# A change to a kernel

A Trainium2 kernel in Tile. Each change is traced through the code before it is run; then its result is given, and at the end why.

## The inputs

From the reference program:

~~~python
kernel_name = 'mk_hybrid_d1_jaxref_r4_ed8cb4'
~~~

The reference program's inputs, by name, type and shape:

~~~text
L0_attn_a_u: float32 [2, 2048, 256]
L0_attn_a_W_in: float32 [1288, 256]
L0_attn_a_conv_w: float32 [768, 4]
L0_attn_a_conv_b: float32 [768]
L0_attn_a_dt_bias: float32 [8]
L0_attn_a_A_log: float32 [8]
L0_attn_a_D: float32 [8]
L0_attn_a_norm_w: float32 [512]
L0_attn_a_W_out: float32 [256, 512]
L0_attn_b_w_qkv: float32 [3072, 256]
L0_attn_b_w_out: float32 [256, 1024]
L0_attn_b_ln_w: float32 [256]
L0_attn_b_ln_b: float32 [256]
L0_ffn_Wr: float32 [8, 256]
L0_ffn_br: float32 [8]
L0_ffn_Wl1: float32 [8, 256, 1024]
L0_ffn_bl1: float32 [8, 1024]
L0_ffn_Wl2: float32 [8, 512, 256]
L0_ffn_bl2: float32 [8, 256]
L0_ffn_biases_N: float32 [8]
~~~

## The kernel

This version passes the check below. Parts that the changes do not touch are left out, as marked.

~~~python
from contextlib import ExitStack
import concourse.bass as bass
import concourse.tile as tile
from concourse import mybir
from concourse.masks import make_identity
from concourse._compat import with_exitstack
F32 = mybir.dt.float32
AF = mybir.ActivationFunctionType
ALU = mybir.AluOpType
AX = mybir.AxisListType
P = 128
DM = 256
KD = DM // P
NB, L = 2, 2048
GT = 4
TG = GT * P
NS = L // TG
EPS = 1e-5
DI = 512
NH, HD = 8, 64
DS = 128
NC = (DI + 2 * DS) // P
KC = 4
AH, AD = 16, 64
AW = AH * AD
NA = AW // P
NE, FH = 8, 512
NHT = FH // P
NT = NB * L
TT = 2 * P
NPT = 2 * NT // TT
NHF = NE - 1
NTT = NPT + NHF
I32 = mybir.dt.int32
# ... lines 35 to 59 left out
):
    nc = tc.nc
    const = ctx.enter_context(tc.tile_pool(name="const", bufs=1))
    xpool = ctx.enter_context(tc.tile_pool(name="x", bufs=1))
    rt1 = ctx.enter_context(tc.tile_pool(name="rt1", bufs=1))
    rt2 = ctx.enter_context(tc.tile_pool(name="rt2", bufs=2))
    fe = ctx.enter_context(tc.tile_pool(name="fe", bufs=2))
    ctx.enter_context(tc.manual_schedule(engines={mybir.EngineType.SP}))
    lnp = ctx.enter_context(tc.tile_pool(name="ln", bufs=2))
    ps = ctx.enter_context(tc.tile_pool(name="ps", bufs=2, space=bass.MemoryType.PSUM))
    def bank(tag, name):
        return ps.tile([P, 512], F32, tag=tag, name=name)
    order = [(b, s) for s in range(NS) for b in range(NB)]
    xg = {}
    def flat(ap):
        return ap.rearrange("b l d -> (b l) d")
    def x_rows(ap, b, s):
        r = b * L + s * TG
        return ap[r : r + TG, :].rearrange("(t p) d -> p t d", p=P)
    def o_rows(ap, b, s):
        r = order.index((b, s)) * TG
        return ap[r : r + TG, :].rearrange("(t p) d -> p t d", p=P)
    def load_x(b, s, rows, more=None):
        n = (s * NB + b) % (6 if more else 4)
        pool = xpool if n < 4 else more
        xg[b, s] = pool.tile([P, GT, DM], F32, tag=f"x{n}", name=f"x{b}{s}", bufs=1)
        nc.sync.dma_start(xg[b, s], rows)
    ident = const.tile([P, P], F32, name="ident")
    make_identity(nc, ident)
    ones = const.tile([P, P], F32, name="ones")
    nc.gpsimd.memset(ones, 1.0)
    tri = const.tile([P, P], F32, name="tri")
# ... lines 92 to 94 left out
    low = const.tile([P, P], F32, name="low")
# ... lines 96 to 98 left out
    mid = const.tile([P, P], F32, name="mid")
    nc.vector.tensor_scalar(mid, tri, tri[:, P // 2 - 1 : P // 2], None, ALU.subtract)
    before = const.tile([P, NE, NE], F32, name="before")
# ... lines 102 to 104 left out
        pattern=[[1, NE], [-1, NE]],
        compare_op=ALU.is_gt,
        fill=0.0,
        base=0,
        channel_multiplier=0,
    )
    mhalf = const.tile([P, GT], F32, name="mhalf")
    nc.gpsimd.memset(mhalf, -0.5)
    load_x(*order[0], x_rows(flat(u), *order[0]))
    ssm_w = tc.tile_pool(name="ssm_w", bufs=1)
    ssm_wp = ssm_w.__enter__()
    w_in_sb = ssm_wp.tile([P, KD, w_in.shape[1]], F32, name="w_in_sb")
    nc.sync.dma_start(w_in_sb, w_in.rearrange("(k p) e -> p k e", p=P))
    def load_const(name, shape, src):
        t = const.tile(shape, F32, name=name)
        nc.sync.dma_start(t, src)
        return t
# ... lines 122 to 129 left out
    w_out_sb = ssm_wp.tile([P, DI // P, DM], F32, name="w_out_sb")
# ... lines 131 to 136 left out
    def count(name, shape, pattern, base=0, mult=0):
        t = const.tile(shape, F32, name=name)
        nc.gpsimd.iota(t, pattern, base=base, channel_multiplier=mult, allow_small_or_imprecise_dtypes=True)
        return t
    region = count("region", [P, NE], [[NT, NE]], base=-1)
    token = const.tile([P, NT // P], I32, name="token")
    nc.gpsimd.iota(token, [[P, NT // P]], base=0, channel_multiplier=1)
    nth = count("nth", [P, NTT], [[1, NTT]])
    steps = count("steps", [P, NT // P], [[P, NT // P]])
    expert = count("expert", [P, NE], [[1, NE]])
    fulls = count("fulls", [P, NT // TT - 1], [[TT, NT // TT - 1]], base=TT - 1)
    nr = (NE * NT + TT) // P
    lane = fe.tile([P, nr], I32, tag="xT", name="lane")
    nc.gpsimd.iota(lane, [[1, nr]], base=0, channel_multiplier=nr)
    nc.vector.tensor_scalar(lane, lane, TT - 1, None, ALU.bitwise_and)
    empty = fe.tile([P, nr, 2], F32, tag="gT", name="empty", bufs=1)
    nc.gpsimd.memset(empty, 0.0)
    nc.vector.tensor_scalar(lane, lane, NT, None, ALU.bitwise_or)
    nc.vector.tensor_copy(empty[:, :, 0].bitcast(I32), lane)
    zero = fe.tile([P, 2, DM], F32, tag="y", name="zero")
    nc.gpsimd.memset(zero, 0.0)
    class Aside:
        def __init__(self):
            self.waiting = []
        def add(self, steps):
            self.waiting.append(steps)
        def step(self, n=1):
            while n and self.waiting:
                try:
                    next(self.waiting[0])
                    n -= 1
                except StopIteration:
                    self.waiting.pop(0)
        def rest(self):
            while self.waiting:
                self.step()
    aside = Aside()
    def layernorm(x, name):
        st = lnp.tile([P, GT, 6], F32, tag="st", name=f"st_{name}")
        mv = lnp.tile([P, GT, 2], F32, tag="mv", name=f"mv_{name}")
        for t in range(GT):
            nc.vector.bn_stats(st[:, t, :], x[:, t, :])
            nc.vector.bn_aggr(mv[:, t, :], st[:, t, :])
        yield
        rs = lnp.tile([P, GT], F32, tag="rs", name=f"rs_{name}")
        nc.vector.tensor_scalar(rs, mv[:, :, 1], EPS, None, ALU.add)
        nc.gpsimd.tensor_tensor(rs, rs, mhalf, ALU.pow)
        yield
        xn = lnp.tile([P, GT, DM], F32, tag="xn", name=f"xn_{name}")
        for t in range(GT):
            nc.vector.tensor_scalar(
                xn[:, t, :], x[:, t, :], mv[:, t, 0:1], rs[:, t : t + 1], ALU.subtract, ALU.mult
            )
        return xn
    def transpose_group(dst, xn, name, scale=None, bias=None):
        for k in range(KD):
            pt = bank("T", f"pt_{name}_{k}")
            for t in range(GT):
                nc.tensor.transpose(pt[:, t * P : (t + 1) * P], xn[:, t, k * P : (k + 1) * P], ident)
            if scale is None:
                nc.scalar.copy(dst[:, k, :], pt)
            else:
                nc.scalar.activation(
                    dst[:, k, :], pt, AF.Identity, bias=bias[:, k : k + 1], scale=scale[:, k : k + 1]
                )
    def apart(i, group, reason):
        tc.declare_no_dep(i.ins, group=group, reason=reason)
        tc.add_to_no_dep_group(group, i.ins)
    class Experts:
        def __init__(self, name, acc):
            self.name, self.acc = name, acc
            self.seq, self.ts, self.tabs, self.next = [], {}, {}, [0, 0, 0]
            self.table = tc.dram_tile([(NE * NT + TT), 2], F32, name=f"table_{name}")
            self.xnd = tc.dram_tile([NT + TT, DM], F32, name=f"xnd_{name}")
            nc.sync.dma_start(self.table.rearrange("(p r) c -> p r c", p=P), empty)
            for to in (self.xnd, acc):
                nc.sync.dma_start(to[NT:, :].rearrange("(h p) d -> p h d", p=P), zero)
            self.off = rt2.tile([P, NE], F32, tag=f"off{name}", name=f"off0_{name}")
            nc.gpsimd.tensor_copy(self.off, region)
            self.pay = const.tile([P, NT // P, 2, 2], F32, name=f"pay_{name}")
            nc.gpsimd.tensor_copy(
                self.pay[:, :, :, 0].bitcast(I32), token.unsqueeze(2).to_broadcast([P, NT // P, 2])
            )
            self.taken = rt2.tile([P, NE], F32, tag=f"taken{name}", name=f"taken_{name}")
            nc.gpsimd.memset(self.taken, 0.0)
        def prepare(self, b, s, tag):
            name = self.name
            nm = f"{name}{b}{s}"
            x = xg[b, s]
            nc.sync.dma_start(o_rows(self.acc, b, s), x)
            xn = yield from layernorm(x, nm)
            nc.sync.dma_start(o_rows(self.xnd, b, s), xn)
            yield
            xT = rt2.tile([P, KD, TG], F32, tag="rxT", name=f"rxT_{nm}", bufs=1)
            transpose_group(xT, xn, nm)
            pr = bank(tag, f"pr_{nm}")
            for t in range(GT):
                for k in range(KD):
# ... lines 235 to 243 left out
            sc = rt2.tile(gn, F32, tag="sc", name=f"sc_{nm}")
# ... lines 245 to 250 left out
            se = rt2.tile(gn, F32, tag="se", name=f"se_{nm}")
            nc.vector.tensor_tensor(se, sc, bias_sb.unsqueeze(1).to_broadcast(gn), ALU.add)
            gt = rt2.tile(gnn, F32, tag="gt", name=f"gt_{nm}")
            eq = rt2.tile(gnn, F32, tag="eq", name=f"eq_{nm}", bufs=1)
# ... lines 255 to 260 left out
            sel = rt2.tile(gn, F32, tag="sel", name=f"sel_{nm}")
# ... lines 262 to 269 left out
            offs = rt2.tile(gn, F32, tag="offs", name=f"offs_{nm}")
            nc.vector.tensor_copy(offs[:, 0, :], self.off)
            for t in range(GT):
                if t + 1 < GT:
                    to = offs[:, t + 1, :]
                else:
                    self.off = to = rt2.tile([P, NE], F32, tag=f"off{name}", name=f"off_{nm}")
                nc.vector.tensor_tensor(to, offs[:, t, :], pk[:, n + t * NE : n + (t + 1) * NE], ALU.add)
            slot = rt2.tile(gn, F32, tag="slot", name=f"slot_{nm}")
            nc.vector.tensor_tensor(slot, offs, pk[:, 0:n].rearrange("p (t n) -> p t n", t=GT), ALU.add)
            nc.vector.tensor_tensor(slot, slot, sel, ALU.mult)
            hi = rt2.tile([P, GT], F32, tag="hi", name=f"hi_{nm}")
            lo = rt2.tile([P, GT], F32, tag="lo", name=f"lo_{nm}")
            nc.vector.tensor_reduce(hi, slot, AX.X, ALU.max)
            nc.vector.tensor_reduce(lo, slot, AX.X, ALU.add)
            at = rt2.tile([P, GT, 2], I32, tag="at", name=f"at_{nm}")
            nc.vector.tensor_tensor(at[:, :, 0], lo, hi, ALU.subtract)
            nc.vector.tensor_copy(at[:, :, 1], hi)
            yield
            mx = rt2.tile([P, GT], F32, tag="mx", name=f"mx_{nm}")
# ... lines 290 to 292 left out
            w = rt2.tile(gn, F32, tag="w", name=f"w_{nm}")
# ... lines 294 to 300 left out
            nc.vector.tensor_tensor(slot, slot, w, ALU.mult)
            nc.vector.tensor_reduce(pay[:, :, 1, 1], slot, AX.X, ALU.add)
            nc.vector.tensor_tensor(w, w, slot, ALU.subtract)
            nc.vector.tensor_reduce(pay[:, :, 0, 1], w, AX.X, ALU.add)
            return pay, at, self.off
        def enter(self, pay, at, off):
            for t in range(GT):
                for c in range(2):
                    i = nc.gpsimd.indirect_dma_start(
                        out=self.table,
                        out_offset=bass.IndirectOffsetOnAxis(ap=at[:, t, c : c + 1], axis=0),
                        in_=pay[:, t, c, :],
                        in_offset=None,
                    )
                    apart(i, f"table_{self.name}", "slots differ")
                    tc.declare_no_dep(i.ins, group=f"rows_{self.name}", reason="slots of full tiles are taken")
                yield
        def plan_early(self, groups, last, off):
            m = last - len(self.seq)
            full = (2 * groups * TG - NE * (TT - 1) + TT - 1) // TT
            assert last <= full and 0 < m <= 16
            name = f"{self.name}e{last}"
            def small(tag, shape):
                return rt1.tile([P, *shape], F32, tag=f"{tag}e", name=f"{tag}_{name}")
            cnt = small("cnt", [NE])
            nc.vector.tensor_tensor(cnt, off, region, ALU.subtract)
            nf = NT // TT - 1
            over = small("over", [NE, nf])
            nc.vector.tensor_tensor(
                over,
                cnt.unsqueeze(2).to_broadcast([P, NE, nf]),
                fulls.unsqueeze(1).to_broadcast([P, NE, nf]),
                ALU.is_gt,
            )
            left = small("left", [NE])
            nc.vector.tensor_reduce(left, over, AX.X, ALU.add)
            nc.vector.tensor_tensor(left, left, self.taken, ALU.subtract)
            cm = small("cm", [NE, NE])
            nc.vector.tensor_tensor(cm, before, left.unsqueeze(1).to_broadcast([P, NE, NE]), ALU.mult)
            ahead = small("ahead", [NE])
            nc.vector.tensor_reduce(ahead, cm, AX.X, ALU.add)
            cum = small("cum", [NE])
            nc.vector.tensor_tensor(cum, ahead, left, ALU.add)
            tn = [P, m, NE]
            past = small("past", [16, NE])[:, :m, :]
            nc.vector.tensor_tensor(
                past,
                nth[:, :m].unsqueeze(2).to_broadcast(tn),
                cum.unsqueeze(1).to_broadcast(tn),
                ALU.is_ge,
            )
            e = small("e", [16])[:, :m]
            nc.vector.tensor_reduce(e, past, AX.X, ALU.add)
            nc.vector.tensor_tensor(
                past, e.unsqueeze(2).to_broadcast(tn), expert.unsqueeze(1).to_broadcast(tn), ALU.is_equal
            )
            move = small("move", [NE])
            nc.vector.tensor_tensor(move, self.taken, ahead, ALU.subtract)
            nc.vector.tensor_tensor(past, past, move.unsqueeze(1).to_broadcast(tn), ALU.mult)
            row = small("row", [16])[:, :m]
            nc.vector.tensor_reduce(row, past, AX.X, ALU.add)
            nc.vector.tensor_tensor(row, row, nth[:, :m], ALU.add)
            nc.vector.tensor_scalar(row, row, float(TT), None, ALU.mult)
            nc.vector.scalar_tensor_tensor(row, e, float(NT), row, ALU.mult, ALU.add)
            plan_i = rt2.tile([P, 2, 16], I32, tag="plane", name=f"plan_{name}")
            nc.vector.tensor_copy(plan_i[:, 0, :m], e)
            nc.vector.tensor_copy(plan_i[:, 1, :m], row)
            nc.vector.tensor_scalar(ahead, ahead, -1.0, float(m), ALU.mult, ALU.add)
            nc.vector.tensor_scalar(ahead, ahead, 0.0, None, ALU.max)
            nc.vector.tensor_tensor(ahead, ahead, left, ALU.min)
            taken = rt2.tile([P, NE], F32, tag=f"taken{self.name}", name=f"taken_{name}")
            nc.vector.tensor_tensor(taken, self.taken, ahead, ALU.add)
            self.taken = taken
            self.seq += [(f"{self.name}e{len(self.seq) + i}", 2, plan_i, i, groups * TG) for i in range(m)]
            self.fetch(self.next[1] + 2, 0)
        def plan(self):
            name = self.name
            NPT = 2 * NT // TT - len(self.seq)
            NTT = NPT + NHF
            cnt = rt1.tile([P, NE], F32, tag="cnt", name=f"cnt_{name}")
            nc.vector.tensor_tensor(cnt, self.off, region, ALU.subtract)
            nk = NT // P
            over = rt1.tile([P, NE, nk], F32, tag="over", name=f"over_{name}")
# ... lines 384 to 389 left out
            def small(tag, shape):
                return rt1.tile([P, *shape], F32, tag=tag, name=f"{tag}_{name}")
# ... lines 392 to 396 left out
            nc.vector.tensor_tensor(left, two, self.taken, ALU.subtract)
            def sums(tag, of):
                cm = small(f"cm{tag}", [NE, NE])
                nc.vector.tensor_tensor(cm, before, of.unsqueeze(1).to_broadcast([P, NE, NE]), ALU.mult)
                cum = small(f"cum{tag}", [NE])
                nc.vector.tensor_reduce(cum, cm, AX.X, ALU.add)
                nc.vector.tensor_tensor(cum, cum, of, ALU.add)
                return cum
# ... lines 405 to 435 left out
            tn = [P, NTT, NE]
            def place(tag, at, cum, of):
                past = small("past", [NTT, NE])
                nc.vector.tensor_tensor(
                    past, at.unsqueeze(2).to_broadcast(tn), cum.unsqueeze(1).to_broadcast(tn), ALU.is_ge
                )
                e = small(f"e{tag}", [NTT])
                nc.vector.tensor_reduce(e, past, AX.X, ALU.add)
                nc.vector.tensor_tensor(past, past, of.unsqueeze(1).to_broadcast(tn), ALU.mult)
                n = small(f"n{tag}", [NTT])
                nc.vector.tensor_reduce(n, past, AX.X, ALU.add)
                return e, n, past
# ... lines 448 to 471 left out
            plan_i = rt1.tile([P, 2, NTT], I32, tag="plan", name=f"plan_{name}")
# ... lines 473 to 481 left out
        def tile(self, i, shape, tag, dtype=F32, bufs=2):
            nm, _, _, _, early = self.seq[i]
            pool = fe if early or i % 2 else self.f2
            return pool.tile(shape, dtype, tag=tag, name=f"{tag}_{nm}", bufs=bufs)
        def rows(self, i):
            nm, nh, plan_i, j, _ = self.seq[i]
            r = nc.sync.value_load(plan_i[0:1, 1, j : j + 1], min_val=0, max_val=NE * NT)
            tab = fe.tile([P, 2, 2], F32, tag="tab", name=f"tab_{nm}", bufs=28)
            i_ = nc.sync.dma_start(
                tab[:, :nh, :], self.table[bass.ds(r, nh * P), :].rearrange("(h p) c -> p h c", p=P)
            )
            if self.seq[i][4]:
                tc.add_to_no_dep_group(f"rows_{self.name}", i_.ins)
            self.tabs[i] = tab
        def load(self, i):
# ... lines 497 to 499 left out
            w1 = self.tile(i, [P, KD, 2 * FH], "w1")
            nc.sync.dma_start(w1, wl1[one].rearrange("n (k p) f -> p (n k) f", p=P))
            w2 = self.tile(i, [P, NHT, DM], "w2")
            nc.sync.dma_start(w2, wl2[one].rearrange("n (k p) d -> p (n k) d", p=P))
            b1 = fe.tile([P, 2 * NHT], F32, tag="b1", name=f"b1_{nm}", bufs=4)
            nc.sync.dma_start(b1, bl1[:, one, :].rearrange("p n j -> p (n j)"))
            b2 = self.tile(i, [P, DM], "b2")
# ... lines 507 to 509 left out
            xs = self.tile(i, [P, 2, DM], "xs")
            self.ts[i] = dict(nm=nm, nh=nh, tab=tab, w1=w1, w2=w2, b1=b1, b2=b2, ids=ids, xs=xs)
        def gather(self, i, h):
            t = self.ts.get(i)
            if t is not None and h < t["nh"]:
                nc.gpsimd.indirect_dma_start(
                    out=t["xs"][:, h, :],
                    out_offset=None,
                    in_=self.xnd[: self.seq[i][4] or NT + TT, :],
                    in_offset=bass.IndirectOffsetOnAxis(ap=t["ids"][:, h, 0:1], axis=0),
                )
        def fetch(self, tables, tiles, gather=True):
            while self.next[0] < min(tables, len(self.seq)):
                self.rows(self.next[0])
                self.next[0] += 1
            while self.next[1] < min(tiles, len(self.seq)):
                self.load(self.next[1])
                self.next[1] += 1
                if gather:
                    for h in range(2):
                        self.gather(self.next[1] - 1, h)
        def turn(self, i):
            t = self.ts[i]
            nm, nh = t["nm"], t["nh"]
            n = nh * P
            pt = bank("B" if self.seq[i][4] else "T", f"pxs_{nm}")
            for k in range(KD):
                for h in range(nh):
                    nc.tensor.transpose(
                        pt[:, k * n + h * P : k * n + (h + 1) * P], t["xs"][:, h, k * P : (k + 1) * P], ident
                    )
            xT = fe.tile([P, KD * TT], F32, tag="xT", name=f"xT_{nm}")
            nc.scalar.copy(xT[:, : KD * n], pt[:, : KD * n])
            t["xT"] = xT[:, : KD * n].rearrange("p (k t) -> p k t", k=KD)
        def up_part(self, t, i, tag):
            nm = t["nm"]
            n = t["nh"] * P
            p = bank(tag, f"pab_{nm}_{i}")
            for q, c in ((0, i), (1, NHT + i)):
                for k in range(KD):
                    nc.tensor.matmul(
                        p[:, q * n : (q + 1) * n],
                        t["w1"][:, k, c * P : (c + 1) * P],
                        t["xT"][:, k, :],
                        start=(k == 0),
                        stop=(k == KD - 1),
                    )
            sa = fe.tile([P, TT], F32, tag="sa", name=f"sa_{nm}_{i}", bufs=3)
            nc.scalar.activation(sa[:, :n], p[:, 0:n], AF.Silu, bias=t["b1"][:, i : i + 1])
            nc.vector.scalar_tensor_tensor(
                t["gT"][:, i, :n], p[:, n : 2 * n], t["b1"][:, NHT + i : NHT + i + 1], sa[:, :n], ALU.add, ALU.mult
            )
        def up(self, i):
            t = self.ts[i]
            nm = t["nm"]
            pool = fe if i % 2 else self.f2
            t["gT"] = pool.tile([P, NHT, TT], F32, tag="gT", name=f"gT_{nm}", bufs=1)
            if t["nh"] == 2:
                for j in range(NHT):
                    self.up_part(t, j, "AB"[j % 2])
                return
            for q in range(2):
                p = bank("AB"[q], f"pab_{nm}_{q}")
                for k in range(KD):
                    nc.tensor.matmul(
                        p,
                        t["xT"][:, k, :],
                        t["w1"][:, k, q * FH : (q + 1) * FH],
                        start=(k == 0),
                        stop=(k == KD - 1),
                    )
                u = self.f2.tile([P, FH], F32, tag=f"u{q}", name=f"u{q}_{nm}", bufs=1)
                if q:
                    nc.vector.tensor_copy(u, p)
                else:
                    nc.scalar.copy(u, p)
                t["u", q] = u
        def fold(self, i):
            t = self.ts[i]
            nm = t["nm"]
            if t["nh"] == 2:
                return
            ps2 = []
            for q in range(2):
                p = bank("AB"[q], f"put_{nm}_{q}")
                for j in range(NHT):
                    nc.tensor.transpose(p[:, j * P : (j + 1) * P], t["u", q][:, j * P : (j + 1) * P], ident)
                ps2.append(p)
            sa = self.f2.tile([P, FH], F32, tag="sh", name=f"sh_{nm}", bufs=1)
            for j in range(NHT):
                c = slice(j * P, (j + 1) * P)
                nc.scalar.activation(sa[:, c], ps2[0][:, c], AF.Silu, bias=t["b1"][:, j : j + 1])
                nc.vector.scalar_tensor_tensor(
                    t["gT"][:, j, :P], ps2[1][:, c], t["b1"][:, NHT + j : NHT + j + 1], sa[:, c], ALU.add, ALU.mult
                )
        def down(self, i, tag, then):
            t = self.ts.pop(i)
            nm, nh = t["nm"], t["nh"]
            po = bank(tag, f"pf_{nm}")
            for h in range(nh):
                for j in range(NHT):
                    nc.tensor.matmul(
                        po[:, h * DM : (h + 1) * DM],
                        t["gT"][:, j, h * P : (h + 1) * P],
                        t["w2"][:, j, :],
                        start=(j == 0),
                        stop=(j == NHT - 1),
                    )
            y = self.tile(i, [P, 2, DM], "y")
            by = fe.tile([P, 2, DM], F32, tag="by", name=f"by_{nm}", bufs=1)
            for h in range(nh):
                g = t["tab"][:, h, 1:2]
                nc.scalar.mul(by[:, h, :], t["b2"], g)
                nc.vector.scalar_tensor_tensor(
                    y[:, h, :], po[:, h * DM : (h + 1) * DM], g, by[:, h, :], ALU.mult, ALU.add
                )
            for h in range(nh):
                n = self.seq[then][1] if then in self.ts else 0
                if n == 2 or n and h:
                    self.gather(then, h if n == 2 else 0)
                elif h:
                    nc.gpsimd.memset(fe.tile([P, 1], F32, tag="sep", name=f"sep_{nm}"), 0.0)
                j = nc.gpsimd.indirect_dma_start(
                    out=self.acc[: self.seq[i][4] or NT + TT, :],
                    out_offset=bass.IndirectOffsetOnAxis(ap=t["ids"][:, h, 0:1], axis=0),
                    in_=y[:, h, :],
                    in_offset=None,
                    compute_op=ALU.add,
                )
                apart(j, f"add_{nm}", "tokens differ")
            if nh == 1 and then in self.ts:
                self.gather(then, self.seq[then][1] - 1)
        def early(self, ready):
            i = 0
            while True:
# ... lines 645 to 655 left out
                t["gT"] = fe.tile([P, NHT, TT], F32, tag="gT", name=f"gT_{t['nm']}", bufs=1)
# ... lines 657 to 663 left out
        def run(self):
            ahead = 3
            first = next(i for i, t in enumerate(self.seq) if not t[4])
            n = len(self.seq)
            with (
                tc.tile_pool(name=f"f2{self.name}", bufs=2) as self.f2,
                tc.manual_schedule(
                    engines={mybir.EngineType.Pool, mybir.EngineType.Activation, mybir.EngineType.DVE}
                ),
            ):
                self.fetch(first + ahead + 1, first + ahead)
                self.turn(first)
                for i in range(first, n):
                    self.fetch(i + ahead + 2, i + ahead + 1, gather=False)
                    self.up(i)
                    if i + 1 < n:
                        self.turn(i + 1)
                    if i > first:
                        self.down(i - 1, "C", i + ahead)
                    else:
                        for h in range(2):
                            self.gather(i + ahead, h)
                    self.fold(i)
                    if i == first + 2:
                        yield
                self.down(n - 1, "C", None)
    ffn = Experts("f", tc.dram_tile([NT + TT, DM], F32, name="resid"))
    last = Experts("g", tc.dram_tile([NT + TT, DM], F32, name="final"))
    with tc.tile_pool(name="ssm1", bufs=1) as s1, tc.tile_pool(name="ssm2", bufs=2) as s2:
        aneg = s1.tile([P, NH], F32, name="aneg")
# ... lines 694 to 701 left out
        for b in range(NB):
            tails[b] = s1.tile([P, NC, KC - 1], F32, tag=f"tail{b}", name=f"tail{b}")
            nc.gpsimd.memset(tails[b], 0.0)
            state[b] = s1.tile([P, DI], F32, tag=f"h{b}", name=f"h{b}")
            nc.gpsimd.memset(state[b], 0.0)
        ZX = DI + NC * P
        def project(b, s):
# ... lines 709 to 711 left out
            xT = s2.tile([P, KD, TG], F32, tag="xT", name=f"xT_{nm}")
# ... lines 713 to 724 left out
            v = s2.tile([P, GT, NH], F32, tag="v", name=f"v_{nm}")
# ... lines 726 to 731 left out
            e = s2.tile([P, GT, NH], F32, tag="e", name=f"e_{nm}")
            nc.vector.scalar_tensor_tensor(e, v, -1.0, v, ALU.mult, ALU.max)
            nc.scalar.activation(e, e, AF.Exp, scale=-1.0)
            r = s2.tile([P, GT, NH], F32, tag="r", name=f"r_{nm}")
# ... lines 736 to 738 left out
            q = s2.tile([P, GT, NH], F32, tag="q", name=f"q_{nm}")
            nc.vector.tensor_tensor(q, r, r, ALU.mult)
            g = s2.tile([P, GT, NH], F32, tag="g", name=f"g_{nm}")
# ... lines 742 to 745 left out
            dt = s2.tile([P, GT, NH], F32, tag="dt", name=f"dt_{nm}")
            nc.vector.tensor_scalar(dt, v, 0.0, None, ALU.max)
            nc.vector.scalar_tensor_tensor(dt, g, 2.0, dt, ALU.mult, ALU.add)
            da = s2.tile([P, GT, NH], F32, tag="da", name=f"da_{nm}")
# ... lines 750 to 759 left out
            row = s2.tile([n, P], F32, tag="row", name=f"row_{nm}")
            nc.scalar.copy(row, pe[0:n, P : 2 * P])
            nc.sync.dma_start(sums[b, s], row)
            cum = s2.tile([P, GT, NH], F32, tag="cum", name=f"cum_{nm}")
            nc.scalar.copy(cum.rearrange("p t h -> p (t h)"), pe[:, 3 * n : 4 * n])
            dec = s2.tile([P, 3, GT, NH], F32, tag="dec", name=f"dec_{nm}")
            nc.scalar.activation(dec.rearrange("p j t h -> p (j t h)"), pe[:, 0 : 3 * n], AF.Exp)
            yield
            pre = s1.tile([P, NC, KC - 1 + TG], F32, tag="pre", name=f"pre_{nm}")
            xc = s2.tile([P, NC, TG], F32, tag="xc", name=f"xc_{nm}")
# ... lines 770 to 801 left out
        def spread(b, s, t):
            lb = s2.tile([P, NH, P], F32, tag="lb", name=f"lb_{b}{s}{t}")
            nc.sync.dma_start(
                lb.rearrange("p h i -> p (h i)"),
                sums[b, s][t * NH : (t + 1) * NH, :].rearrange("h i -> (h i)").partition_broadcast(P),
            )
            return lb
        def chunk_front(b, s, t, g, lb):
# ... lines 810 to 815 left out
            sz = s2.tile([P, DI], F32, tag="sz", name=f"sz_{nm}")
            nc.scalar.activation(sz, pz, AF.Silu)
            lt = s2.tile([P, NH, P], F32, tag="lt", name=f"lt_{nm}", bufs=3)
# ... lines 819 to 827 left out
            dtx = s2.tile([P, DI], F32, tag="dtx", name=f"dtx_{nm}")
            dtxh = dtx.rearrange("p (h d) -> p h d", h=NH)
            nc.vector.tensor_tensor(dtxh, pxh, g["dt"][:, t, :].unsqueeze(2).to_broadcast(per_head), ALU.mult)
            xd = s2.tile([P, DI], F32, tag="xd", name=f"xd_{nm}")
# ... lines 832 to 837 left out
            bt = s2.tile([P, P], F32, tag="bt", name=f"bt_{nm}")
            nc.scalar.copy(bt, pb[:, 0:P])
            gm = s2.tile([P, P], F32, tag="gm", name=f"gm_{nm}")
            nc.vector.tensor_tensor(gm, pb[:, P : 2 * P], tri, ALU.mult)
            wx = s2.tile([P, DI], F32, tag="wx", name=f"wx_{nm}")
# ... lines 843 to 850 left out
        def chunk_back(b, s, t, g, f):
# ... lines 852 to 857 left out
            y = s2.tile([P, DI], F32, tag="y", name=f"y_{nm}", bufs=3)
# ... lines 859 to 882 left out
        def chunk_out(b, s, t, y):
            nm = f"{b}{s}{t}"
            yt = s2.tile([P, DI], F32, tag="yt", name=f"yt_{nm}")
            ss = s2.tile([P, 1], F32, tag="ss", name=f"ss_{nm}")
# ... lines 887 to 910 left out
        done, routed, between = None, 0, iter(())
        EARLY = {3: 5, 4: 9, 5: 13, 6: 17, 7: 21}
        tiles, late = Aside(), Aside()
        tiles.add(ffn.early(None))
        def routing(b, s):
            nonlocal routed
            routed_group = yield from ffn.prepare(b, s, "B")
            routed += 1
            late.add(entering(routed, routed_group))
            if routed + 3 < len(order):
                load_x(*order[routed + 3], x_rows(flat(u), *order[routed + 3]))
        def entering(n, group):
            if n < len(order):
                for _ in range(3 if n < 4 else 7):
                    yield
            yield from ffn.enter(*group)
            if n in EARLY:
                ffn.plan_early(n, EARLY[n], group[2])
        for i, (b, s, t) in enumerate(chunks):
# ... lines 930 to 934 left out
            if t == GT - 1:
                while aside.waiting and j < len(order) and order[j] not in groups:
                    aside.step()
            tiles.step()
# ... lines 939 to 962 left out
    attw = ctx.enter_context(tc.tile_pool(name="attw", bufs=1))
    w_qkv_sb = attw.tile([P, KD, 3, AW], F32, name="w_qkv_sb")
    w_o_sb = attw.tile([P, NA, DM], F32, name="w_o_sb")
# ... lines 966 to 969 left out
    nc.sync.dma_start(w_qkv_sb.rearrange("p k j e -> p k (j e)"), w_qkv.rearrange("(k p) e -> p k e", p=P))
    nc.sync.dma_start(w_o_sb, w_o.rearrange("(k p) d -> p k d", p=P))
    for _ in late:
        pass
    with tc.tile_pool(name="att1", bufs=1) as a1, tc.tile_pool(name="att2", bufs=2) as a2:
        SCALE = DM ** -0.5
        wvT = a1.tile([P, NA, TG], F32, tag="o0", name="wvT")[:, :, :DM]
        for c in range(0, NA, 2):
            pt = bank("T", f"pwv_{c}")
            for i in range(2):
                for k in range(KD):
# ... lines 981 to 984 left out
                    )
            nc.scalar.copy(wvT[:, c : c + 2, :], pt.rearrange("p (c d) -> p c d", c=2))
        w_ov = a1.tile([P, KD, DM], F32, name="w_ov")
        pw = bank("T", "pwov")
        for k in range(KD):
            for c in range(NA):
                nc.tensor.matmul(
                    pw[:, k * DM : (k + 1) * DM],
                    wvT[:, c, k * P : (k + 1) * P],
                    w_o_sb[:, c, :],
# ... lines 995 to 999 left out
        EARLY = {4: 5, 6: 9}
        def entered(experts, b, s):
            group = yield from experts.prepare(b, s, "T")
            yield from experts.enter(*group)
            n = order.index((b, s)) + 1
            if n in EARLY:
                experts.plan_early(n, EARLY[n], group[2])
                tiles.step()
        def front(s):
# ... lines 1009 to 1011 left out
            for i in range(2):
                x = xg[i, s]
                st = lnp.tile([P, GT, 6], F32, tag="st", name=f"st_l{i}{s}")
                mv = lnp.tile([P, GT, 2], F32, tag="mv", name=f"mv_l{i}{s}")
# ... lines 1016 to 1018 left out
                rs = lnp.tile([P, 2, GT], F32, tag="rs2", name=f"rs_l{i}{s}")
# ... lines 1020 to 1025 left out
            for i in range(2):
                x, mv, rs = xg[i, s], mvs[i], rss[i]
                xn = lnp.tile([P, GT, DM], F32, tag="xn", name=f"xn_m{i}{s}")
# ... lines 1029 to 1033 left out
                t = a2.tile([P, KD, TG], F32, tag=f"xT{i}", name=f"axT_{i}{s}")
# ... lines 1035 to 1039 left out
            xd = a2.tile([P, KD, TG], F32, tag="xdT", name=f"axd_{s}")
# ... lines 1041 to 1054 left out
        def scores(s, ts):
            xT, xd = inputs[s]
            if s not in sums:
                sums[s] = a2.tile([P, GT, 2, AH], F32, tag="sums", name=f"sums_{s}")
            def proj(tag, j, src, t, half, nm):
                p = bank(tag, nm)
                for k in range(KD):
                    nc.tensor.matmul(
                        p,
                        src[:, k, t * P : (t + 1) * P],
                        w_qkv_sb[:, k, j, half * TG : (half + 1) * TG],
                        start=(k == 0),
                        stop=(k == KD - 1),
                    )
                return p
            nh = TG // AD
            for t in ts:
                for half in range(AW // TG):
                    nm = f"{s}{t}{half}"
                    pk = proj("A", 1, xd, t, half, f"pk_{nm}")
                    kd = a2.tile([P, TG], F32, tag="kd", name=f"kd_{nm}")
                    nc.scalar.mul(kd, pk, SCALE)
                    qk = a2.tile([P, 2, TG], F32, tag="qk", name=f"qk_{nm}")
# ... lines 1078 to 1087 left out
        def weights(s):
# ... lines 1089 to 1096 left out
            row = a2.tile([n, TG], F32, tag="row", name=f"prow_{s}")
            nc.vector.tensor_copy(row, pt[0:n, :])
            nc.sync.dma_start(prob[s], row)
            o = [a1.tile([P, NA, TG], F32, tag=f"o{i}", name=f"o{i}_{s}") for i in range(2)]
            for c in range(0, NA, NA // 2):
                for i in range(2):
                    for h in range(2):
# ... lines 1104 to 1169 left out
        for s in range(NS):
# ... lines 1171 to 1181 left out
            if s + 1 < NS:
                scores(s + 1, range(GT // 2, GT))
                weights(s + 1)
        aside.rest()
        last.plan()
        tiles.rest()
    for _ in last.run():
        pass
    for k, (b, s) in enumerate(order):
        q = nc.sync if k % 2 else nc.scalar
        q.dma_start(
            out[b, s * TG : (s + 1) * TG, :].rearrange("(p r) d -> p (r d)", p=P),
            last.acc[k * TG : (k + 1) * TG, :].rearrange("(p r) d -> p (r d)", p=P),
        )
_OUT = ((NB, L, DM), "float32")
def _laid_out(i):
    import numpy as np
    def a(x):
        return np.ascontiguousarray(np.asarray(x))
    def g(name):
        return np.asarray(i[name])
    def columns(v):
        return a(v.reshape(-1, P).T)
    m, b, f = "L0_attn_a_", "L0_attn_b_", "L0_ffn_"
    return {
        "u": a(g(m + "u")),
        "w_in": a(g(m + "W_in").T),
        "conv_w": a(g(m + "conv_w").reshape(NC, P, KC).transpose(1, 0, 2)),
        "conv_b": columns(g(m + "conv_b")),
        "dt_bias": a(g(m + "dt_bias")),
        "a_log": a(g(m + "A_log")),
        "d_skip": a(g(m + "D")),
        "norm_w": columns(g(m + "norm_w")),
        "w_out": a(g(m + "W_out").T),
        "w_qkv": a(g(b + "w_qkv").reshape(AH, 3, AD, DM).transpose(3, 1, 0, 2).reshape(DM, 3 * AW)),
        "w_o": a(g(b + "w_out").T),
        "ln_w": columns(g(b + "ln_w")),
        "ln_b": columns(g(b + "ln_b")),
        "w_r": a(g(f + "Wr").T),
        "b_r": a(g(f + "br")),
        "wl1": a(g(f + "Wl1")),
        "bl1": a(g(f + "bl1").reshape(NE, 2 * NHT, P).transpose(2, 0, 1)),
        "wl2": a(g(f + "Wl2")),
        "bl2": a(g(f + "bl2")),
        "biases": a(g(f + "biases_N")),
    }
def kernel(**inputs):
# ... lines 1229 to 1235 left out
    for name, v in _laid_out(inputs).items():
        arrays[f"in_{name}_dram"] = v
        args.append(nc.dram_tensor(f"in_{name}_dram", v.shape, _mybir.dt.from_np(v.dtype), kind="ExternalInput").ap())
    shape, dtype = _OUT
    args.append(nc.dram_tensor("out_0_dram", shape, _mybir.dt.from_np(_np.dtype(dtype)), kind="ExternalOutput").ap())
# ... lines 1241 to 1245 left out
~~~

## The check

Each version is built for the chip and then run in the instruction-level simulator with its race detector on. The run must end, and the outputs must be finite and agree with the reference within bounds. A version can fail by a data race, a semaphore race, a deadlock, NaN or inf, wrong values, a read of memory that it has not written, or a refusal by the build. The simulator fills memory that was never written with NaN and refuses most reads of bytes that still belong to an earlier tile. Tile gives a tile its slot at its first write; tiles of one tag take their slots in the order in which the code first writes them, while other ready work may be reordered; a deadlock over slots is found when the kernel is built.

## Change 1, to the kernel above

~~~diff
--- before.py
+++ after.py
@@ -139,8 +139,14 @@
         nc.gpsimd.iota(t, pattern, base=base, channel_multiplier=mult, allow_small_or_imprecise_dtypes=True)
         return t
     region = count("region", [P, NE], [[NT, NE]], base=-1)
-    token = const.tile([P, NT // P], I32, name="token")
-    nc.gpsimd.iota(token, [[P, NT // P]], base=0, channel_multiplier=1)
+    def ids(name, shape, pattern, base=0):
+        t = const.tile(shape, I32, name=name)
+        nc.gpsimd.iota(t, pattern, base=base, channel_multiplier=1)
+        return t
+    token = ids("token", [P, NT // P], [[P, NT // P]])
+    place = ids("place", [P, NS, NB, GT], [[TG, NS], [L, NB], [P, GT]])
+    early_t = count("early_t", [P, TT // P], [[P, TT // P]], base=-TT, mult=1)
+    spare = count("spare", [P, TT // P, NE], [[NE * P, TT // P], [P, NE]], base=NE * NT + TT, mult=1)
     nth = count("nth", [P, NTT], [[1, NTT]])
     steps = count("steps", [P, NT // P], [[P, NT // P]])
     expert = count("expert", [P, NE], [[1, NE]])
@@ -149,8 +155,9 @@
     lane = fe.tile([P, nr], I32, tag="xT", name="lane")
     nc.gpsimd.iota(lane, [[1, nr]], base=0, channel_multiplier=nr)
     nc.vector.tensor_scalar(lane, lane, TT - 1, None, ALU.bitwise_and)
-    empty = fe.tile([P, nr, 2], F32, tag="gT", name="empty", bufs=1)
+    empty = fe.tile([P, nr, 3], F32, tag="gT", name="empty", bufs=1)
     nc.gpsimd.memset(empty, 0.0)
+    nc.vector.tensor_copy(empty[:, :, 2].bitcast(I32), lane)
     nc.vector.tensor_scalar(lane, lane, NT, None, ALU.bitwise_or)
     nc.vector.tensor_copy(empty[:, :, 0].bitcast(I32), lane)
     zero = fe.tile([P, 2, DM], F32, tag="y", name="zero")
@@ -203,27 +210,38 @@
         tc.declare_no_dep(i.ins, group=group, reason=reason)
         tc.add_to_no_dep_group(group, i.ins)
     class Experts:
-        def __init__(self, name, acc):
-            self.name, self.acc = name, acc
+        def __init__(self, name, acc, direct=False):
+            self.name, self.acc, self.direct = name, acc, direct
             self.seq, self.ts, self.tabs, self.next = [], {}, {}, [0, 0, 0]
-            self.table = tc.dram_tile([(NE * NT + TT), 2], F32, name=f"table_{name}")
+            n = NE * NT + TT
+            self.table = tc.dram_tile([n + (NE * TT if direct else 0), 3], F32, name=f"table_{name}")
             self.xnd = tc.dram_tile([NT + TT, DM], F32, name=f"xnd_{name}")
-            nc.sync.dma_start(self.table.rearrange("(p r) c -> p r c", p=P), empty)
-            for to in (self.xnd, acc):
+            nc.sync.dma_start(self.table[:n, :].rearrange("(p r) c -> p r c", p=P), empty)
+            for to in (self.xnd,) if direct else (self.xnd, acc):
                 nc.sync.dma_start(to[NT:, :].rearrange("(h p) d -> p h d", p=P), zero)
             self.off = rt2.tile([P, NE], F32, tag=f"off{name}", name=f"off0_{name}")
             nc.gpsimd.tensor_copy(self.off, region)
-            self.pay = const.tile([P, NT // P, 2, 2], F32, name=f"pay_{name}")
-            nc.gpsimd.tensor_copy(
-                self.pay[:, :, :, 0].bitcast(I32), token.unsqueeze(2).to_broadcast([P, NT // P, 2])
-            )
+            self.pay = const.tile([P, NT // P, 2, 3], F32, name=f"pay_{name}")
+            for c, of in ((0, token), (2, place.rearrange("p s b t -> p (s b t)"))):
+                nc.gpsimd.tensor_copy(
+                    self.pay[:, :, :, c].bitcast(I32), of.unsqueeze(2).to_broadcast([P, NT // P, 2])
+                )
+            self.rest = None
+            if direct:
+                self.rest = const.tile([P, TT // P, 3], F32, name=f"rest_{name}")
+                nc.gpsimd.memset(self.rest, 0.0)
+                for c, base in ((0, NT), (2, 0)):
+                    nc.gpsimd.iota(
+                        self.rest[:, :, c].bitcast(I32), [[P, TT // P]], base=base, channel_multiplier=1
+                    )
             self.taken = rt2.tile([P, NE], F32, tag=f"taken{name}", name=f"taken_{name}")
             nc.gpsimd.memset(self.taken, 0.0)
         def prepare(self, b, s, tag):
             name = self.name
             nm = f"{name}{b}{s}"
             x = xg[b, s]
-            nc.sync.dma_start(o_rows(self.acc, b, s), x)
+            to = x_rows(self.acc, b, s) if self.direct else o_rows(self.acc, b, s)
+            nc.sync.dma_start(to, x)
             xn = yield from layernorm(x, nm)
             nc.sync.dma_start(o_rows(self.xnd, b, s), xn)
             yield
@@ -277,6 +295,15 @@
                 nc.vector.tensor_tensor(to, offs[:, t, :], pk[:, n + t * NE : n + (t + 1) * NE], ALU.add)
             slot = rt2.tile(gn, F32, tag="slot", name=f"slot_{nm}")
             nc.vector.tensor_tensor(slot, offs, pk[:, 0:n].rearrange("p (t n) -> p t n", t=GT), ALU.add)
+            if self.rest is not None and (b, s) == order[0]:
+                k = TT // P
+                kn = [P, k, NE]
+                free = rt1.tile(kn, F32, name="free_at")
+                nc.vector.tensor_tensor(free, slot[:, :k, :], early_t.unsqueeze(2).to_broadcast(kn), ALU.subtract)
+                nc.vector.tensor_tensor(free, free, spare, ALU.subtract)
+                nc.vector.scalar_tensor_tensor(free, sel[:, :k, :], 1.0, free, ALU.subtract, ALU.mult)
+                self.free = rt1.tile(kn, I32, name="free")
+                nc.vector.tensor_tensor(self.free, spare, free, ALU.subtract)
             nc.vector.tensor_tensor(slot, slot, sel, ALU.mult)
             hi = rt2.tile([P, GT], F32, tag="hi", name=f"hi_{nm}")
             lo = rt2.tile([P, GT], F32, tag="lo", name=f"lo_{nm}")
@@ -304,6 +331,19 @@
             nc.vector.tensor_reduce(pay[:, :, 0, 1], w, AX.X, ALU.add)
             return pay, at, self.off
         def enter(self, pay, at, off):
+            if self.rest is not None:
+                rest, self.rest = self.rest, None
+                for t in range(TT // P):
+                    for e in range(NE):
+                        i = nc.gpsimd.indirect_dma_start(
+                            out=self.table,
+                            out_offset=bass.IndirectOffsetOnAxis(ap=self.free[:, t, e : e + 1], axis=0),
+                            in_=rest[:, t, :],
+                            in_offset=None,
+                        )
+                        apart(i, f"free_{self.name}", "slots differ")
+                        if e % 2:
+                            yield
             for t in range(GT):
                 for c in range(2):
                     i = nc.gpsimd.indirect_dma_start(
@@ -486,7 +526,7 @@
         def rows(self, i):
             nm, nh, plan_i, j, _ = self.seq[i]
             r = nc.sync.value_load(plan_i[0:1, 1, j : j + 1], min_val=0, max_val=NE * NT)
-            tab = fe.tile([P, 2, 2], F32, tag="tab", name=f"tab_{nm}", bufs=28)
+            tab = fe.tile([P, 2, 3], F32, tag="tab", name=f"tab_{nm}", bufs=28)
             i_ = nc.sync.dma_start(
                 tab[:, :nh, :], self.table[bass.ds(r, nh * P), :].rearrange("(h p) c -> p h c", p=P)
             )
@@ -559,7 +599,7 @@
             nc.vector.scalar_tensor_tensor(
                 t["gT"][:, i, :n], p[:, n : 2 * n], t["b1"][:, NHT + i : NHT + i + 1], sa[:, :n], ALU.add, ALU.mult
             )
-        def up(self, i):
+        def up(self, i, between=None):
             t = self.ts[i]
             nm = t["nm"]
             pool = fe if i % 2 else self.f2
@@ -567,6 +607,8 @@
             if t["nh"] == 2:
                 for j in range(NHT):
                     self.up_part(t, j, "AB"[j % 2])
+                    if between is not None and j == 1:
+                        between()
                 return
             for q in range(2):
                 p = bank("AB"[q], f"pab_{nm}_{q}")
@@ -605,11 +647,13 @@
         def down(self, i, tag, then):
             t = self.ts.pop(i)
             nm, nh = t["nm"], t["nh"]
-            po = bank(tag, f"pf_{nm}")
+            pos = [bank(tag, f"pf_{nm}")] * 2
+            if i == len(self.seq) - 1:
+                pos[1] = bank(tag, f"pf1_{nm}")
             for h in range(nh):
                 for j in range(NHT):
                     nc.tensor.matmul(
-                        po[:, h * DM : (h + 1) * DM],
+                        pos[h][:, h * DM : (h + 1) * DM],
                         t["gT"][:, j, h * P : (h + 1) * P],
                         t["w2"][:, j, :],
                         start=(j == 0),
@@ -621,8 +665,9 @@
                 g = t["tab"][:, h, 1:2]
                 nc.scalar.mul(by[:, h, :], t["b2"], g)
                 nc.vector.scalar_tensor_tensor(
-                    y[:, h, :], po[:, h * DM : (h + 1) * DM], g, by[:, h, :], ALU.mult, ALU.add
+                    y[:, h, :], pos[h][:, h * DM : (h + 1) * DM], g, by[:, h, :], ALU.mult, ALU.add
                 )
+            c = 2 if self.direct else 0
             for h in range(nh):
                 n = self.seq[then][1] if then in self.ts else 0
                 if n == 2 or n and h:
@@ -630,8 +675,8 @@
                 elif h:
                     nc.gpsimd.memset(fe.tile([P, 1], F32, tag="sep", name=f"sep_{nm}"), 0.0)
                 j = nc.gpsimd.indirect_dma_start(
-                    out=self.acc[: self.seq[i][4] or NT + TT, :],
-                    out_offset=bass.IndirectOffsetOnAxis(ap=t["ids"][:, h, 0:1], axis=0),
+                    out=self.acc if self.direct else self.acc[: self.seq[i][4] or NT + TT, :],
+                    out_offset=bass.IndirectOffsetOnAxis(ap=t["ids"][:, h, c : c + 1], axis=0),
                     in_=y[:, h, :],
                     in_offset=None,
                     compute_op=ALU.add,
@@ -673,11 +718,11 @@
             ):
                 self.fetch(first + ahead + 1, first + ahead)
                 self.turn(first)
-                for i in range(first, n):
+                assert self.seq[-1][1] == 2
+                for i in range(first, n - 1):
                     self.fetch(i + ahead + 2, i + ahead + 1, gather=False)
                     self.up(i)
-                    if i + 1 < n:
-                        self.turn(i + 1)
+                    self.turn(i + 1)
                     if i > first:
                         self.down(i - 1, "C", i + ahead)
                     else:
@@ -686,9 +731,10 @@
                     self.fold(i)
                     if i == first + 2:
                         yield
+                self.up(n - 1, lambda: self.down(n - 2, "C", None))
                 self.down(n - 1, "C", None)
     ffn = Experts("f", tc.dram_tile([NT + TT, DM], F32, name="resid"))
-    last = Experts("g", tc.dram_tile([NT + TT, DM], F32, name="final"))
+    last = Experts("g", flat(out), direct=True)
     with tc.tile_pool(name="ssm1", bufs=1) as s1, tc.tile_pool(name="ssm2", bufs=2) as s2:
         aneg = s1.tile([P, NH], F32, name="aneg")
         nc.scalar.activation(aneg, alog, AF.Exp)
@@ -973,7 +1019,7 @@
         pass
     with tc.tile_pool(name="att1", bufs=1) as a1, tc.tile_pool(name="att2", bufs=2) as a2:
         SCALE = DM ** -0.5
-        wvT = a1.tile([P, NA, TG], F32, tag="o0", name="wvT")[:, :, :DM]
+        wvT = fe.tile([P, NA, DM], F32, tag="w1", name="wvT")
         for c in range(0, NA, 2):
             pt = bank("T", f"pwv_{c}")
             for i in range(2):
@@ -984,7 +1030,7 @@
                         ident,
                     )
             nc.scalar.copy(wvT[:, c : c + 2, :], pt.rearrange("p (c d) -> p c d", c=2))
-        w_ov = a1.tile([P, KD, DM], F32, name="w_ov")
+        w_ov = attw.tile([P, KD, DM], F32, name="w_ov")
         pw = bank("T", "pwov")
         for k in range(KD):
             for c in range(NA):
@@ -1094,7 +1140,7 @@
                 nc.tensor.transpose(
                     pt[0:n, t * P : (t + 1) * P], p[:, t].rearrange("p i h -> p (i h)"), ident
                 )
-            row = a2.tile([n, TG], F32, tag="row", name=f"prow_{s}")
+            row = a2.tile([n, TG], F32, tag="row", name=f"prow_{s}", bufs=1)
             nc.vector.tensor_copy(row, pt[0:n, :])
             nc.sync.dma_start(prob[s], row)
             o = [a1.tile([P, NA, TG], F32, tag=f"o{i}", name=f"o{i}_{s}") for i in range(2)]
@@ -1187,12 +1233,6 @@
         tiles.rest()
     for _ in last.run():
         pass
-    for k, (b, s) in enumerate(order):
-        q = nc.sync if k % 2 else nc.scalar
-        q.dma_start(
-            out[b, s * TG : (s + 1) * TG, :].rearrange("(p r) d -> p (r d)", p=P),
-            last.acc[k * TG : (k + 1) * TG, :].rearrange("(p r) d -> p (r d)", p=P),
-        )
 _OUT = ((NB, L, DM), "float32")
 def _laid_out(i):
     import numpy as np
~~~

### Trace

1. The diff in order.
   - Constants: `ids` builds `token` and `place` (I32); `count` builds `early_t` and `spare` (F32).
   - `empty`: three columns, column 2 = `lane` before the OR.
   - `Experts.__init__`: `direct`; table of 3 columns, plus NE*TT rows if direct; no padding rows of `acc` if direct; `pay` 3 wide; `rest` tile.
   - `prepare`: x goes to `x_rows` if direct; `self.free` computed on the first group.
   - `enter`: 16 extra scatters of `rest`.
   - `rows`: `tab` 3 wide.
   - `up`: `between` hook.
   - `down`: second C bank for the last tile; index column `c`; whole `acc` if direct.
   - `run`: last trip peeled, with an assert.
   - `last` accumulates into `flat(out)`; the final copies go.
   - `wvT` moves to `fe` tag "w1", `w_ov` to `attw`; `row` gets bufs=1.

2. Constants. `place` has pattern `[[TG, NS], [L, NB], [P, GT]]`: at s=0,b=0,t=1,p=5 it is 133; at s=1,b=1,t=0 it is 512+2048+p; the last is 1536+2048+384+127 = 4095. `order` has s outside and b inside, so flattening `p (s b t)` gives the group index times GT plus t, the index `token` uses. The output has 4096 rows, so all lie in bounds. `spare` = 33024 + 1024t + 128e + p, at most 35071; the direct table has 33024+2048 = 35072 rows. All values stay below 2^24, so fp32 is exact.

3. Name clashes. `plan` defines its own `place`, local to it; `__init__` reads the outer tile. `ids` in `load` is set in unprinted lines, and its use there is local. `early_t`, `spare`, `free` meet no printed rival. `free_at` and `free` in `rt1` have distinct names, as the `t = const.tile(..., name=name)` tiles of `count` must have, so neither waits for the other's slot.

4. `empty`: nr = 33024/128 = 258, so 258*3*4 = 3096 bytes, under gT's 4*256*4 = 4096. Column 2 takes `lane` & 255 before the in-place OR with NT; both are VectorE accesses of `lane` that Tile orders. The DMA writes `self.table[:n, :]`, 128*258 rows of 3. Rows from n on are written by scatters only: `rows` reads at most from 32768 through 33023. No unwritten read arises.

5. Are destinations unique inside one accumulating scatter? The Trainium skill's DMA page says a repeated index keeps only one addend. Padding now carries places 0..255, which are real output rows. A token with place below 256 is one of the first 256 in order, so it sits among rows e*NT..e*NT+255, an expert's first tile. Later tiles hold only later tokens, whose places are at least 256, and their pads have distinct lanes. What of the first tile?

6. The first tile relies on `free`. With sel=0 the result is `spare + (slot - early_t - spare)` = slot - early_t; with sel=1 it is `spare`. slot = e*NT - 1 + c, with c selected tokens up to i inclusive, and early_t = i - 256. Hence the row is e*NT + 256 - (i+1-c). For the first unselected token it is e*NT+255; with 60 selected among 256, the last, the 196th, gets e*NT+60. The first 60 rows go to the selected ones. So the 256 rows are covered exactly, and a pad carries the place of an unselected token, as `rest[:, t, 2]` = 128t+p. Tokens from 256 on overwrite from row 60 upward. Real and pad places therefore differ, across both halves too, which matters since `apart(j, f"add_{nm}"...)` drops the order between halves. The suspicion fails.

7. Order of `rest` against real entries. The free scatters join group `free_g`; the real ones declare no dependence on `table_g` and `rows_g` only. A WAW between them on `self.table` stays, so real entries land later. Among the 16, regions differ by e, ranks by token, and the spare rows are distinct. `self.free` is written in `prepare` of `order[0]`, before that group's `enter`. `slot` is used before `slot * sel`, so the value is the raw one. The operands are SBUF on VectorE; the I32 output mirrors `at`.

8. `rest` contents: memset, then iota with bases NT and 0. Gathers through column 0 hit xnd rows 4096..4351, which the retained `zero` DMA fills. The weight column is 0, so y = finite*0 + b2*0 = 0. No NaN follows.

9. Output ordering. `prepare` writes x to `flat(out)` rows 512 at a time on SP; adds come from GpSimd on all of `self.acc`. Previously an early slice limited conflicts; now each later x write waits for earlier early adds. Can this cycle? SP keeps program order, and an early add needs only loads traced before it, so every edge points backward in the program. The same history of accesses orders an x write before the adds that follow it, since `out` is an ordinary tensor that Tile traces by access; nothing here declares these pairs free. The removed final copies only read `final` and carried no other wait.

10. Indices: `ids[:, h, c : c + 1]`, c=2 for direct. `ids` is a view of `tab` from unprinted lines of `load`; with the three-wide `tab` column 2 exists. `ffn` keeps c=0 and `o_rows`. `pay` rows of 3 match table rows of 3 in `enter`; the cut that sets `pay` is unprinted.

11. `run`, with n tiles. At i=n-2: up(n-2), turn(n-1), down(n-3), fold(n-2). Then up(n-1) emits parts 0 and 1, down(n-2), parts 2 and 3, then down(n-1). gT alternates `fe`/`f2` by parity: n-1 needs n-3's slot, whose down is already traced, and n-2's is separate. `then` is None, absent from `ts`, so no gather. The skipped fetch had nothing left, as i+ahead+1 already passed n. The assert on `seq[-1][1]` depends on unprinted lines of `plan`; no guess is made.

12. PSUM: tags T, A, B, C with bufs=2 make 8 banks. The last down takes both C slots: pf and pf1 wait for n-3's and n-2's readers, traced earlier. For other tiles `pos` is the same bank twice, as before. Each half writes its own column range with its own start, and the first half is finished before the second begins.

13. `wvT`: 8*256*4 = 8192 bytes, equal to w1's 2*1024*4, so the tag does not grow. Its writes come after the drained `late`, and its readers precede later w1 loads, so slots pass in program order. `w_ov` moves 2048 bytes from a1 to attw, `row` drops one 2048-byte buffer, and const grows by under 1 KiB. The full total cannot be formed. `row` with one buffer waits for the SP DMA to `prob[s]`, which depends on nothing later.

14. Extra yields: `enter` of the first group gains 8. Generators in `aside` run one at a time, so `off` and `at` cannot be overtaken, and `aside.rest()` drains them before `last.plan()`. Pacing against x reuse sits in unprinted lines.

15. Weighing: the riskiest new access is the accumulate of zero-weight pads into real output rows; the `free` formula with `rest` column 2 closes it. Ordering on `out` rests on Tile's tracing. Remaining doubt lies in space and the assert. The forecast is that the version passes.

Verdict before the run: it passes the check (chance of passing: 77 in 100).

### Result

The version failed with a data race.

~~~text
RaceCondition: Single-core race (core 0)
WRITE(table_g_175) without proper synchronization with prior op WRITE(table_g_175) that updates DMASW2_49 to 448, but this WRITE only waited on DMASW2_49 >= 432. Both are SDMA packets (numbered per (queue, engine) ring, over the whole run, in the order their producers registered them): prior is packet #218 on SWDGE queue 0 (qPoolDynamic) engine 15; current is packet #225 on SWDGE queue 0 (qPoolDynamic) engine 0: different SDMA engines of one queue, and nothing but a waited semaphore orders packets across engines. Remedy: wait the earlier DMA's semaphore before issuing the later one, or keep ev [cut]
Prior Instruction I-9343 :  PL DMACopy wait:S[DMASW2_49]>=432 out=[dt.float32@table_g_175_set:[[3, 35072], [1, 3]]] in=[dt.float32@rest_g_184_set+3:[[6, 128], [1, 3]], dt.int32@free_9210_set+12:[[16, 128], [1, 1]], R[Pool_last_index_9341]] queue=qPoolDynamic mode=Copy oob_is_err=True cce_op=AluOpType.bypass single_packet=False ant_dge_precooked=False  update:S[DMASW2_49]+=16
Current Instruction I-9405 :  PL DMACopy wait:S[DMASW1_49]>=448 out=[dt.float32@table_g_175_set:[[3, 35072], [1, 3]]] in=[dt.float32@pay_g_181_set+12:[[192, 128], [1, 3]], dt.int32@at_g00_9217_set+4:[[8, 128], [1, 1]], R[Pool_last_index_9403]] queue=qPoolDynamic mode=Copy oob_is_err=True cce_op=AluOpType.bypass single_packet=False ant_dge_precooked=False  update:S[DMASW1_49]+=16
~~~

## Trying a fix

Prior I-9343 writes `rest` t=1 through `free` offset 12 (t=1, e=4). Current I-9405 writes `pay` t=2, c=0, and itself waits only DMASW1_49>=448, so the prior's 448 on DMASW2_49 is uncovered. Code order puts it eight scatters later; packets 218 and 225 and the lanes say seven, so one real scatter was passed. Likely the first real scatter takes the edges to the sixteen free ones and replaces them in Tile's history; its siblings, declared apart by `apart(i, f"table_...` , inherit none and overtake it. Tokens from 256 overwrite pad rows, so order matters. The added `free_` loop set this off. The first group must chain its scatters. Early direct adds, now against all of `self.acc`, have a like shape: their second half may need an edge too.

~~~diff
--- before.py
+++ after.py
@@ -332,5 +332,6 @@
             return pay, at, self.off
         def enter(self, pay, at, off):
-            if self.rest is not None:
+            first = self.rest is not None
+            if first:
                 rest, self.rest = self.rest, None
                 for t in range(TT // P):
@@ -353,5 +354,6 @@
                         in_offset=None,
                     )
-                    apart(i, f"table_{self.name}", "slots differ")
+                    if not first:
+                        apart(i, f"table_{self.name}", "slots differ")
                     tc.declare_no_dep(i.ins, group=f"rows_{self.name}", reason="slots of full tiles are taken")
                 yield
@@ -682,5 +684,6 @@
                     compute_op=ALU.add,
                 )
-                apart(j, f"add_{nm}", "tokens differ")
+                if not (self.direct and self.seq[i][4]):
+                    apart(j, f"add_{nm}", "tokens differ")
             if nh == 1 and then in self.ts:
                 self.gather(then, self.seq[then][1] - 1)
~~~

The first real scatter waits for the free ones, and each of the next seven waits for its predecessor, so none can overtake. Later groups come behind that chain on the Pool queue by their place in the code, though only their first scatter carries an edge to it. Early adds into `out` are chained likewise. No tile grows. The remaining doubt is the tracing of `out` itself, the unprinted `plan` lines and the space total; passing is somewhat likelier than not. Chance of passing: 62 in 100.

The patched version passed the check.

The run confirms that the reported race is gone; the patched version was not run on a chip. The eight scatters of the first group now wait on one another although their slots differ, which is more order than needed. "The first group must chain its scatters" is too strong: any wait that covers all fillers and is sure to come ahead of the scatters that reach their rows would do. Later groups still rest on Pool order, which Tile may change; the early-add hunk is unproven.

## Why change 1 failed

The deciding rule is the DMA page's in the Trainium skill: nothing orders DMAs across the 16 engines except a waited semaphore, so one filler having landed says nothing of those issued after it. Before the change, token scatters used distinct slots, and the printed write ahead of them was the one `empty` DMA. A chip could be harmed too (not run): a filler landing last would erase a token's entry and its contribution.

The trace in hindsight. Step 7 went wrong: "A WAW between them on `self.table` stays, so real entries land later." It assumed that a surviving dependence between the two sets means that every token scatter waits for all 16 fillers. No wait was counted. Step 9 carries the same assumption over to `out` ("orders an x write before the adds that follow it"): the second half of an early add is declared apart from the first, and no printed line shows that it waits for the x writes.

The printed code made this suspect. `apart` calls both `tc.declare_no_dep` and `tc.add_to_no_dep_group`, on the fillers and on the token scatters alike, so no dependency on the table orders the members of either set. Each token scatter therefore needs the completion of every filler whose slots it can reach, through its own wait or through one that is sure to come ahead of it on the Pool queue, and no line secured that.

Step 6 had already found the shared bytes ("Tokens from 256 on overwrite from row 60 upward"), so the colliding pair was in hand. Step 15 then ranked the accumulate into output rows as the riskiest access, instead of this overwrite.

To carry over. When a change adds a second set of indirect DMAs, excused from ordering among themselves, whose bytes a later set overwrites, check that each member of the later set waits, itself or behind a wait that is sure to come ahead of it on its queue, for every member whose bytes it can reach. A wait for one member does not cover those issued after it, because only completion semaphores order DMAs across engines, and a wait made by one member of the later set does not hold a sibling that may be issued before it.
